# A change to a kernel

A Trainium2 kernel in raw Bass. Each change is traced through the code before it is run; then its result is given, and at the end why.

## The inputs

The reference program's inputs, by name, type and shape:

~~~text
x: float32 [8192, 128]
adj: int32 [8192, 8192]
L0_gnn_W: float32 [128, 128]
L0_gnn_a: float32 [256, 1]
L1_gnn_W: float32 [128, 128]
L1_gnn_a: float32 [64, 1]
L1_gnn_gamma: float32 [128]
L1_gnn_beta: float32 [128]
L2_gnn_W: float32 [128, 128]
L2_gnn_b: float32 [128]
L3_gnn_W_w: float32 [128, 128]
L3_gnn_W_b: float32 [128]
L3_gnn_a: float32 [256, 1]
~~~

## The kernel

This version passes the check below. Parts that the changes do not touch are left out, as marked.

~~~python
import concourse.bass as bass
from concourse import mybir
from contextlib import ExitStack
from math import exp
F32 = mybir.dt.float32
F16 = mybir.dt.float16
F8 = mybir.dt.float8e5
I32 = mybir.dt.int32
U8 = mybir.dt.uint8
U16 = mybir.dt.uint16
ALU = mybir.AluOpType
ACT = mybir.ActivationFunctionType
AX = mybir.AxisListType
RMAX = bass.bass_isa.ReduceOp.max
P = 128
BW = 2048
BANK = 512
SLOTS = 4
QR = 4
# ... lines 20 to 24 left out
BIT_EQ1 = 1
BIT_2_M7 = 13
# ... lines 27 to 39 stand in the diff
EB = 3
PROJECTIONS = 3
SPLIT = 4096.0
def graph_layers(nc, x, x_t, adj, w0, w0_t, a0, w1, gamma, beta, w2_t, b2, w3, w3_t, a3, b3, out):
    N, D = x.shape
    NT = N // P
    NB = N // BW
    BT = BW // P
    NQ = NT // SLOTS
    TURNS = NQ // QR
    BK = BW // BANK
    NG = -(-BT // GT)
    with ExitStack() as ctx:
        def sb(name, shape, dt):
            return ctx.enter_context(nc.sbuf_tensor(name, shape, dt))
# ... lines 55 to 60 left out
        w_row = sb("w_row", [P, N], F32)
# ... lines 62 to 64 left out
        prob = sb("prob", [P, SLOTS, BW], F32)
# ... lines 66 to 71 left out
        mask = prob[:, :, :].rearrange("p s w -> p (s w)").bitcast(F16).rearrange(
# ... lines 73 to 75 left out
        res = sb("res", [P, BT, D], F32)
        sq = sb("sq", [P, BW], F32)
        sq3 = sq[:, :].rearrange("p (t d) -> p t d", d=D)
        x_t_sb = [prob[:, 3, :], res[:, :, :].rearrange("p t d -> p (t d)"), sq[:, :], sums_t[:, :]]
        s1_wide = {layer: sb(f"s1_wide{layer}", [P, P], F32) for layer in (0, 3)}
# ... lines 81 to 87 stand in the diff
        fold_t = sb("fold_t", [P, P], F32)
        proj = [sb(f"proj{n}", [P, D + 1], F32) for n in range(4)]
        w_raw = sb("w_raw", [P, 4, D], F32)
        w_tr = [prob[:, 2, n * D:(n + 1) * D] for n in range(2)]
        gamma_b = sb("gamma_b", [P, D], F32)
        beta_b = sb("beta_b", [P, D], F32)
        a_cols = sb("a_cols", [P, 4], F32)
# ... lines 95 to 103 stand in the diff
        mean_b = sb("mean_b", [P, D], F32)
        t_wide = fold_t[:, :]
# ... lines 106 to 110 left out
        den = sb("den", [P, 4, BT], F32)
        s2_rel = den[:, :, :].rearrange("p a t -> p (a t)")
        stat = sb("stat", [P, 5, BT], F32)
# ... lines 114 to 119 stand in the diff
        weights_in = sem("weights_in")
        x_loaded = sem("x_loaded")
        x_t_in = [sem(f"x_t_in{n}") for n in range(4)]
        consts_ready = sem("consts_ready")
        fold_ready = sem("fold_ready")
# ... lines 125 to 136 left out
        out_stored = sem("out_stored")
        named = {}
        def of(layer, name):
            key = f"l{layer}_{name}"
            if key not in named:
                named[key] = sem(key)
            return named[key]
        LAYERS = (0, 1, 2, 3)
        ATTENTION = {0: 0.01, 3: 0.2}
        MEAN_ROWS = (0, 1, 3)
        LAYER_NORMS = {0: 1, 1: 2, 2: 1, 3: 1}
        def is_at(index, n):
            return isinstance(index, int) and index == n
        def kind(layer):
            return "attention" if layer in ATTENTION else "mask"
        def nothing():
            pass
        NOTHING = [nothing] * (QR * SLOTS)
        def at_places(layer, items):
            per_turn = PLACES_OF_TURN[kind(layer)]
            late = [[] for _ in range(max([place for place, _ in items] + [0]) // per_turn * per_turn + per_turn)]
# ... lines 158 to 166 stand in the diff
                for c in range(QR):
                    quad(ib, turn, c, late[c * per_quad:(c + 1) * per_quad])
            def one(ib, late):
                straight = len(late) // per_turn
                for turn in range(straight):
                    turn_of(ib, turn, late[turn * per_turn:(turn + 1) * per_turn])
                turn_ends = max(TURNS - 1 if peel_last else TURNS, straight)
                if turn_ends - straight > 1:
                    with eng.Fori(straight, turn_ends) as turn:
                        turn_of(ib, turn, NOTHING)
                else:
                    for turn in range(straight, turn_ends):
                        turn_of(ib, turn, NOTHING)
# ... lines 180 to 186 stand in the diff
        @block.sync
        def _(sp):
# ... lines 189 to 196 left out
            for n in range(NB):
                sp.dma_start(x_t_sb[n], x_t[:, n * BW:(n + 1) * BW]).then_inc(x_t_in[n], 16)
# ... lines 199 to 206 left out
            for layer in (1, 2, 3):
                for c in range(QR):
                    if layer == 1:
                        sp.wait_ge(of(0, "prob_ready"), NB * NT - SLOTS + (c + 1))
                        sp.wait_ge(adj_coded, NB * NT - SLOTS + (c + 1))
# ... lines 212 to 226 left out
                        sp.dma_start(quad_u8[:, c, :, :], code_quads[turn * QR + c])\
                            .then_inc(of(layer, f"code_in{c}"), 16)
# ... lines 229 to 240 stand in the diff
                pool.wait_ge(of(layer, "smax_ready"), 1)
                nc.gpsimd.partition_all_reduce(s_max[:, 1:2], s_max[:, 0:1], P, RMAX).then_inc(of(layer, "s_all"), 1)
        @block.scalar
        def _(act):
# ... lines 245 to 252 stand in the diff
                    .then_inc(of(layer, "exps_ready"), 1)
            def first_rows(g):
                act.wait_ge(of(0, "row_ready"), g + 1)
                src = acc[:, g, :] if g < BK else small[:, :]
# ... lines 257 to 264 stand in the diff
                act.wait_ge(of(layer, "prob_used"), count)
                src = x_in if layer == 0 else x_cur
                nc.scalar.activation(xs[:, k, 1:D], src[:, j, 1:D], ACT.Identity, scale=v_nat[:, j],
                                     bias=v_mean[:, j]).then_inc(of(layer, "xs_ready"), 1)
                nc.scalar.copy(xs[:, k, 0:1], v_nat[:, j]).then_inc(of(layer, "xs_ready"), 1)
            def take_sums(layer, ib):
                if layer in ATTENTION:
                    act.wait_ge(of(layer, "prob_used"), ib * NT + (NT + SLOTS))
# ... lines 273 to 277 left out
            def pieces(layer, ib):
                norms = LAYER_NORMS[layer]
                def deviations(n, tiles):
                    act.wait_ge(of(layer, "means_ready"), ib * norms + (n + 1))
                    for t in tiles:
                        ins = nc.scalar.activation(sq3[:, t, :], res[:, t, :], ACT.Square, bias=stat[:, 0, t:t + 1],
# ... lines 284 to 286 left out
                    ins.then_inc(of(layer, "squared"), 1)
                    act.wait_ge(of(layer, "squared"), ib * norms + (n + 1))
                    nc.scalar.activation(stat[:, 2, :], stat[:, 1, :], ACT.Sqrt, scale=1.0 / D, bias=eps_c[:, 0:1])\
                        .then_inc(of(layer, "std_ready"), 1)
                def normalize(n, tiles):
                    act.wait_ge(of(layer, "scales_ready"), ib * norms + (n + 1))
                    to_x = layer == 0 or (layer == 1 and n == 1)
                    for t in tiles:
                        to = x_cur[:, bass.ds(ib * BT + t, 1), :].rearrange("p a d -> p (a d)") if to_x else res[:, t, :]
                        ins = nc.scalar.activation(to, res[:, t, :], ACT.Identity, scale=stat[:, 3, t:t + 1],
                                                   bias=stat[:, 4, t:t + 1])
                    if tiles[-1] == BT - 1:
# ... lines 299 to 316 stand in the diff
                    nc.scalar.activation(parts[layer + 1][:, bass.ds(ib, 1), 0, :, 1:D].rearrange("p b t d -> p (b t) d"),
                                         x_cur[:, bass.ds(ib * BT, BT), 1:D],
# ... lines 319 to 321 left out
                for n in range(norms):
                    late[f"deviations_{n}a"] = lambda n=n: deviations(n, upper)
# ... lines 324 to 330 stand in the diff
                for k in range(SLOTS):
                    step = ib * NT + q * SLOTS + k
                    j = bass.ds(q * SLOTS + k, 1)
                    if layer == 0:
                        act.wait_ge(adj_in[k], (ib * NQ + q) * 16 + 16)
                        act.wait_ge(code_stored[k], (ib * NQ + q) * 16 + 16)
                    stationary(layer, j, k, step + 1)
                    if layer == 0:
                        nc.scalar.activation(code_f8[:, k, :].rearrange("p (a h) -> p h a", h=2),
                                             adj_sb[:, k, :].rearrange("p (h a) -> p h a", h=2), ACT.Exp,
                                             scale=CODE_SCALE, bias=code_bias[:, 0:1], saturate=False)\
                            .then_inc(adj_coded, 1)
                        act.wait_ge(adj_coded, step + 1)
                        act.dma_start(code_dram[step], code[:, k, :]).then_inc(code_stored[k], 16)
                    else:
                        if k == 0 and c == 0 and is_at(turn, 0) and is_at(ib, 0):
                            act.wait_ge(of(3, "row_capped"), 1)
                        elif k == 0 and c == 0 and is_at(turn, 0):
                            act.wait_ge(of(3, "row_capped"), ib + 1)
                        nc.scalar.activation(prob[:, k, :], w_row[:, bass.ds(ib * BW, BW)], ACT.Relu,
                                             scale=r_nat[:, j], bias=minus_1[:, 0:1]).then_inc(of(3, "t_ready"), 1)
                    if k == 1 and c == 0 and is_at(turn, 0) and not is_at(ib, 0):
                        take_sums(layer, ib - 1)
                    late[k]()
            def mask_quad(layer, ib, turn, c, late):
                if c == 0 and is_at(turn, 0) and not is_at(ib, 0):
# ... lines 357 to 363 stand in the diff
                if layer in ATTENTION:
                    exps(layer)
                    if layer == 0:
                        for g in range(BK):
                            first_rows(g)
# ... lines 369 to 386 stand in the diff
            count = [0]
            def link(ins):
                count[0] += 1
# ... lines 390 to 396 stand in the diff
                nc.vector.memset(fold_t[0:1, :], -1.0).then_inc(fold_ready, 1)
                nc.vector.memset(proj[0][:, 0:1], -1.0).then_inc(fold_ready, 1)
                dve.wait_ge(fold_ready, 4)
                nc.vector.memset(fold_t[0:1, 0:1], 0.0).then_inc(fold_ready, 1)
                nc.vector.memset(proj[0][0:1, 0:1], 0.0).then_inc(fold_ready, 1)
                for n in range(4):
# ... lines 403 to 408 stand in the diff
                link(nc.vector.tensor_copy(proj[3][:, 0:D], epi[0][:, 2 * D:3 * D]))
                link(nc.vector.tensor_copy(proj[2][0:1, 0:D], b2_row[:, :]))
                link(nc.vector.tensor_copy(proj[3][0:1, 0:D], b3_b[0:1, :]))
                nc.vector.tensor_scalar(s1_wide[0][:, :], ones[:, :], epi[1][:, 0:1], None, ALU.mult)\
# ... lines 413 to 419 stand in the diff
            def first_s():
                for ib in range(NB):
                    dve.wait_ge(s0_ready, ib + 1)
                    nc.vector.tensor_copy(s_nat[:, ib * BT:(ib + 1) * BT, :], SNAT).then_inc(s0_used, 1)
            def add_h(n):
                if n == 0:
                    dve.wait_ge(x_loaded, 16)
                dve.wait_ge(h_ready, n + 1)
                nc.vector.tensor_tensor(x_cur[:, 4 * n:4 * n + 4, :], epi[n % EB][:, :].rearrange("p (t d) -> p t d", d=D),
                                        x_in[:, 4 * n:4 * n + 4, :], ALU.add).then_inc(h_used, 1)
# ... lines 430 to 447 stand in the diff
                                        ALU.min).then_inc(of(layer, "row_capped"), 1)
            def attention_rows(layer):
                al = ATTENTION[layer]
# ... lines 451 to 457 stand in the diff
                    for n in range(BK):
                        add_h(n)
# ... lines 460 to 467 left out
                if layer == 0:
                    nc.vector.scalar_tensor_tensor(v_mean[:, :], v_nat[:, :], -1.0, s_nat[:, :, 1], ALU.mult,
                                                   ALU.mult).then_inc(of(layer, "bias_ready"), 1)
# ... lines 471 to 477 stand in the diff
                norms = LAYER_NORMS[layer]
                def mark(ins):
                    done[0] += 1
                    ins.then_inc(of(layer, "chain"), 1)
                def tie(ins):
                    mark(ins)
                    dve.wait_ge(of(layer, "chain"), ib * CHAIN[layer] + done[0])
                def residual(groups):
                    t0, t1 = groups[0] * GT, min(groups[-1] * GT + GT, BT)
                    for g in groups:
                        dve.wait_ge(of(layer, "proj_ready"), ib * NG + (g + 1))
# ... lines 489 to 492 left out
                    dve.wait_ge(of(layer, "chain"), ib * CHAIN[layer] + done[0])
# ... lines 494 to 499 left out
                    if groups[0] == 0:
                        if layer == 3:
                            dve.wait_ge(out_stored, ib * 16 + 16)
                        else:
                            dve.wait_ge(of(layer, "x_stored"), ib + 1)
                    for g in groups:
                        for t in range(g * GT, min(g * GT + GT, BT)):
                            k = t - g * GT
                            src = epi[g % EB][:, k * (D + 1):k * (D + 1) + D]
                            if layer == 1:
                                ins = nc.vector.tensor_scalar(res[:, t, :], src, den[:, 3, t:t + 1], None, ALU.mult)
                            else:
                                ins = nc.vector.scalar_tensor_tensor(
# ... lines 513 to 524 stand in the diff
                    tie(nc.vector.tensor_reduce(stat[:, 4, :], res[:, :, :], AX.X, ALU.add))
                    nc.vector.tensor_scalar(stat[:, 0, :], stat[:, 4, :], -1.0 / D, None, ALU.mult)\
                        .then_inc(of(layer, "means_ready"), 1)
                def scales(n):
                    dve.wait_ge(of(layer, "std_ready"), ib * norms + (n + 1))
                    tie(nc.vector.reciprocal(stat[:, 3, :], stat[:, 2, :]))
                    nc.vector.tensor_tensor(stat[:, 4, :], stat[:, 3, :], stat[:, 0, :], ALU.mult)\
                        .then_inc(of(layer, "scales_ready"), 1)
                def own_norm():
                    dve.wait_ge(of(layer, "normed"), ib + 1)
                    tie(nc.vector.tensor_tensor(res[:, :, :], res[:, :, :],
                                                gamma_b[:, :].unsqueeze(1).to_broadcast([P, BT, D]), ALU.mult))
# ... lines 537 to 552 stand in the diff
                    hi_lo = parts[layer + 1][:, bass.ds(ib, 1), :, :, :].rearrange("p b h t d -> p (b h) t d")
                    for h in range(2):
                        nc.vector.tensor_scalar(hi_lo[:, h, :, 0:1], ones[:, 0:BT].unsqueeze(2), 1.0 - h, None, ALU.mult)
                    nc.vector.scalar_tensor_tensor(hi_lo[:, 1, :, 1:D], x_cur[:, bass.ds(ib * BT, BT), 1:D], SPLIT,
                                                   hi_lo[:, 0, :, 1:D], ALU.mult, ALU.subtract)\
# ... lines 558 to 567 stand in the diff
            def adjacency_quad(ib, turn, c, late):
                q = turn * QR + c
                for pair in range(0, SLOTS, 2):
                    step = ib * NT + q * SLOTS + pair
                    for k in range(pair, pair + 2):
# ... lines 573 to 576 left out
                        nc.vector.tensor_scalar(prob[:, k, :], w_row[:, bass.ds(ib * BW, BW)], r_nat[:, j],
                                                1.0, ALU.mult, ALU.max).then_inc(of(0, "t_ready"), 1)
                    for k in range(pair, pair + 2):
                        dve.wait_ge(of(0, "t_ready"), step + (k - pair + 1))
                        dve.wait_ge(adj_in[k], (ib * NQ + q) * 16 + 16)
                        nc.vector.scalar_tensor_tensor(prob[:, k, :], adj_sb[:, k, :], 0.0, prob[:, k, :],
                                                       ALU.is_gt, ALU.mult).then_inc(of(0, "prob_ready"), 1)
# ... lines 584 to 600 left out
            def attention_quad(ib, turn, c, late):
                q = turn * QR + c
                codes_in(3, ib, turn, c)
                nc.vector.tensor_scalar(quad_u16[:, c, :, :], quad_u16[:, c, :, :], 0x101 << BIT_GT0, None,
                                        ALU.bitwise_and).then_inc(of(3, "mask_ready"), 1)
                dve.wait_ge(of(3, "mask_ready"), ib * NQ + q + 1)
                for k in range(SLOTS):
                    dve.wait_ge(of(3, "t_ready"), ib * NT + q * SLOTS + (k + 1))
                    halves = prob[:, k, :].rearrange("p (h a) -> p h a", h=2)
                    nc.vector.scalar_tensor_tensor(halves, halves, 1.0,
                                                   quad_u8[:, c, k, :].rearrange("p (a h) -> p h a", h=2),
                                                   ALU.add, ALU.mult).then_inc(of(3, "prob_ready"), 1)
                    late[k]()
            prepare_weights()
            first_s()
            for layer in LAYERS:
                if layer == 3:
# ... lines 618 to 647 stand in the diff
                pe.wait_ge(s1_wide_ready, 1)
                if g >= BK:
                    pe.wait_ge(s0_used, NB)
                    pe.wait_ge(of(0, "row_exps"), g)
                b = g % BK
                nc.tensor.matmul(acc[:, b, :] if g < BK else small[:, :], s1_wide[0][:, :],
                                 x_t_sb[g // BK][:, b * BANK:(b + 1) * BANK], start=True, stop=True)\
                    .then_inc(of(0, "row_ready"), 1)
            def first_s():
                for ib in range(NB):
# ... lines 658 to 663 left out
                    for t in range(BT):
                        mm = nc.tensor.matmul(SNAT[:, t, :], x_t_sb[ib][:, t * P:(t + 1) * P], sv0[:, :],
                                              start=True, stop=True)
                    mm.then_inc(s0_ready, 1)
            def h_products(n):
                if n >= EB:
                    pe.wait_ge(h_used, n - EB + 1)
                for k in range(4):
                    t = n % BK * 4 + k
# ... lines 673 to 700 stand in the diff
                            k = t - g * GT
# ... lines 702 to 729 stand in the diff
                first, last = is_at(turn, 0) and c == 0, is_at(turn, TURNS - 1) and c == QR - 1
# ... lines 731 to 734 left out
                for k in range(SLOTS):
# ... lines 736 to 740 left out
                    for h in range(1 if layer in ATTENTION else 2):
                        for b in range(BK):
                            if start and h == 0:
                                pe.wait_ge(of(layer, "sums_ready"), ib * BK + (b + 1))
                            if layer in ATTENTION:
                                mm = nc.tensor.matmul(acc[:, b, :], xs[:, k, :], prob[:, k, b * BANK:(b + 1) * BANK],
                                                      start=start, stop=stop)
                            else:
                                w = parts[layer][:, bass.ds(turn, 1), h, c * SLOTS + k, :].rearrange("p a d -> p (a d)")
                                mm = nc.tensor.matmul(acc[:, b, :], w, mask[:, c % MR, k, b * BANK:(b + 1) * BANK],
                                                      start=start and h == 0, stop=stop and h == 1)
                    if layer in ATTENTION:
                        mm.then_inc(of(layer, "prob_used"), 1)
                    elif k == SLOTS - 1:
                        mm.then_inc(quad_used, 1)
# ... lines 756 to 763 left out
            for layer in LAYERS:
                if layer in ATTENTION:
                    pe.sem_inc(of(layer, "prob_used"), SLOTS)
                elif layer == 1:
                    pe.sem_inc(quad_used, MR)
                if layer:
                    pe.wait_ge(of(layer - 1, "sums_ready"), NB * BK + BK)
# ... lines 771 to 792 stand in the diff
    "adj": lambda i: i["adj"].T.reshape(i["adj"].shape[1] // P, P, i["adj"].shape[0] // BW, BW)
# ... lines 794 to 817 left out
~~~

## The check

Each version is built for the chip and then run in the instruction-level simulator with its race detector on. The run must end, and the outputs must be finite and agree with the reference within bounds. A version can fail by a data race, a semaphore race, a deadlock, NaN or inf, wrong values, a read of memory that it has not written, or a refusal by the build. The simulator fills memory that was never written with NaN and refuses most reads of bytes that still belong to an earlier tile.

## Change 1, to the kernel above

~~~diff
--- before.py
+++ after.py
@@ -27,13 +27,19 @@
 MR = 2
 PLACES = {
     "attention": {"project_1": 0, "project_2": 3, "project_3": 6, "residual_1": 4, "residual_2": 7,
-                  "residual_3": 10, "mean_rows": 13, "means_0": 16, "deviations_0a": 17, "deviations_0b": 18,
-                  "scales_0": 21, "normalize_0a": 22, "normalize_0b": 23, "put": 27, "finish": 27, "split": 29},
+                  "residual_3": 10, "mean_rows_a": 12, "mean_rows_b": 14, "means_0": 16, "deviations_0a": 17,
+                  "deviations_0b": 19, "scales_0": 22, "normalize_0a": 23, "normalize_0b": 25, "store": 27,
+                  "finish_0": 28, "split": 30},
     "mask": {"project_1": 0, "project_2": 2, "project_3": 4, "residual_1": 4, "residual_2": 6,
-             "residual_3": 8, "mean_rows": 9, "means_0": 10, "deviations_0a": 11, "deviations_0b": 11,
-             "scales_0": 13, "normalize_0a": 14, "normalize_0b": 14, "own_norm": 16, "means_1": 17,
-             "deviations_1a": 17, "deviations_1b": 17, "scales_1": 20, "normalize_1a": 21,
-             "normalize_1b": 21, "put": 15, "next_s": 14, "finish": 23, "split": 23},
+             "residual_3": 8, "mean_rows_a": 9, "mean_rows_b": 9, "means_0": 10, "deviations_0a": 11,
+             "deviations_0b": 11, "scales_0": 13, "normalize_0a": 14, "normalize_0b": 14, "own_norm": 16,
+             "means_1": 17, "deviations_1a": 17, "deviations_1b": 17, "scales_1": 20, "normalize_1a": 21,
+             "normalize_1b": 21, "put": 15, "s2": 16, "turn": 14, "turned": 17, "s1_rows": 18, "s1_stored": 19,
+             "finish_0": 17, "finish_1": 23, "split": 23},
+    "tail": {"put": 0, "turn": 0, "turned": 4, "s1_rows": 4, "s1_stored": 8, "finish_0": 6},
+    "mean_0": {"mean": 17, "mean_copied": 22},
+    "mean_1": {"column": 17, "column_copied": 22, "mean": 19, "mean_copied": 23},
+    "mean_3": {"column": 10, "column_copied": 15, "mean": 14, "mean_copied": 19},
 }
 PLACES_OF_TURN = {"attention": QR * SLOTS, "mask": QR * SLOTS // 2}
 GT = 3
@@ -81,7 +87,7 @@
         xs = sb("xs", [P, SLOTS, D], F32)
         ident = sb("ident", [P, P], F32)
         ones = sb("ones", [P, P], F32)
-        inv_n = sb("inv_n", [P, P], F32)
+        s2_row = sb("s2_row", [P, D], F32)
         eps_c = sb("eps_c", [P, 1], F32)
         minus_1 = sb("minus_1", [P, 1], F32)
         code_bias = sb("code_bias", [P, 1], F32)
@@ -95,9 +101,9 @@
         b3_col = sb("b3_col", [P, 1], F32)
         b2_row = sb("b2_row", [1, D], F32)
         b3_wide = prob[:, 2, 2 * D:3 * D]
+        a2_wide = prob[:, 2, 3 * D:4 * D]
         b3_b = sb("b3_b", [P, D], F32)
         sv0 = sb("sv0", [P, 2], F32)
-        sv3 = sb("sv3", [P, 1], F32)
         c3 = sb("c3", [P, 1], F32)
         s_nat = sb("s_nat", [P, NT, 2], F32)
         x_part = sb("x_part", [P, NB, D], F32)
@@ -114,6 +120,7 @@
         acc = ctx.enter_context(nc.psum_tensor("acc", [P, BK, BANK], F32))
         epi = [ctx.enter_context(nc.psum_tensor(f"epi{n}", [P, BANK], F32)) for n in range(EB)]
         small = ctx.enter_context(nc.psum_tensor("small", [P, BANK], F32))
+        banks = [e[:, :] for e in epi] + [small[:, :]]
         SNAT = small[:, 16:16 + 2 * BT].rearrange("p (t c) -> p t c", c=2)
         MEAN = small[:, 128:256]
         COL = small[:, 256:257]
@@ -158,9 +165,15 @@
             for place, piece in items:
                 late[place].append(piece)
             return [(lambda those=those: [piece() for piece in those]) for those in late]
+        def items(where, pieces):
+            return [(PLACES[where][name], piece) for name, piece in pieces.items() if name in PLACES[where]]
         def placed(layer, pieces):
-            return at_places(layer, [(PLACES[kind(layer)][name], piece) for name, piece in pieces.items()])
-        def blocks(eng, layer, quad, first_late, after_first, pieces, peel_last=False):
+            return at_places(layer, items(kind(layer), pieces))
+        def run(pieces, but=()):
+            for name, piece in pieces.items():
+                if name not in but:
+                    piece()
+        def blocks(eng, layer, quad, first_late, pieces, peel_last=False):
             per_turn = PLACES_OF_TURN[kind(layer)]
             per_quad = per_turn // QR
             def turn_of(ib, turn, late):
@@ -180,7 +193,6 @@
                 for turn in range(turn_ends, TURNS):
                     turn_of(ib, turn, NOTHING)
             one(0, first_late)
-            after_first()
             with eng.Fori(1, NB) as ib:
                 one(ib, placed(layer, pieces(ib - 1)))
         block = ctx.enter_context(nc.Block())
@@ -229,12 +241,11 @@
         @block.gpsimd
         def _(pool):
             nc.gpsimd.memset(ones[:, :], 1.0).then_inc(consts_ready, 1)
-            nc.gpsimd.memset(inv_n[:, :], 1.0 / N).then_inc(consts_ready, 1)
             nc.gpsimd.memset(eps_c[:, :], EPS).then_inc(consts_ready, 1)
             nc.gpsimd.memset(minus_1[:, :], -1.0).then_inc(consts_ready, 1)
             nc.gpsimd.memset(code_bias[:, :], CODE_BIAS).then_inc(consts_ready, 1)
             nc.gpsimd.memset(ident[:, :], 0.0).then_inc(consts_ready, 1)
-            pool.wait_ge(consts_ready, 6)
+            pool.wait_ge(consts_ready, 5)
             nc.gpsimd.affine_select(out=ident[:, :], in_=ident[:, :], compare_op=ALU.not_equal, fill=1.0, base=0,
                                     pattern=[[-1, P]], channel_multiplier=1).then_inc(consts_ready, 1)
             for layer in ATTENTION:
@@ -245,8 +256,6 @@
             def exps(layer):
                 al = ATTENTION[layer]
                 act.wait_ge(of(layer, "logs_ready"), 1)
-                if layer:
-                    act.wait_ge(of(layer - 1, "x_stored"), NB + 1)
                 nc.scalar.activation(r_nat[:, :], s2_rel, ACT.Exp, scale=1.0 - al)\
                     .then_inc(of(layer, "exps_ready"), 1)
                 nc.scalar.activation(v_nat[:, :], s2_rel, ACT.Exp, scale=al)\
@@ -257,8 +266,7 @@
                 nc.scalar.activation(w_row[:, g * BANK:(g + 1) * BANK], src, ACT.Exp, scale=1.0 - ATTENTION[0],
                                      bias=w_bias[:, 0:1]).then_inc(of(0, "row_exps"), 1)
             def last_rows(ib):
-                if ib == 0:
-                    act.wait_ge(of(3, "s1_copied"), NB * BK + EB)
+                act.wait_ge(of(3, "s1_copied"), (ib + 2) * BK)
                 nc.scalar.activation(w_row[:, ib * BW:(ib + 1) * BW], w_row[:, ib * BW:(ib + 1) * BW], ACT.Exp,
                                      scale=1.0 - ATTENTION[3], bias=w_bias[:, 0:1]).then_inc(of(3, "row_exps"), BK)
             def stationary(layer, j, k, count):
@@ -299,18 +307,21 @@
                         ins.then_inc(of(layer, "x_stored" if to_x else "normed"), 1)
                 def put_result():
                     act.wait_ge(of(layer, "normed"), ib + 1)
-                    if layer == 3:
-                        act.dma_start(out.rearrange("(b t p) d -> b p t d", p=P, t=BT)[ib], res[:, :, :])\
-                            .then_inc(out_stored, 16)
-                        return
                     nc.scalar.copy(x_cur[:, bass.ds(ib * BT, BT), :], res[:, :, :]).then_inc(of(layer, "x_stored"), 1)
+                def store():
+                    act.wait_ge(of(layer, "normed"), ib + 1)
+                    act.dma_start(out.rearrange("(b t p) d -> b p t d", p=P, t=BT)[ib], res[:, :, :])\
+                        .then_inc(out_stored, 16)
+                def turned():
+                    act.wait_ge(of(2, "s2_summed"), ib + 1)
                     for g in range(BK):
                         act.wait_ge(of(layer, "tr_ready"), ib * BK + (g + 1))
-                        nc.scalar.copy(sq[:, g * BANK:(g + 1) * BANK], epi[g % EB][:, :])\
+                        nc.scalar.copy(sq[:, g * BANK:(g + 1) * BANK], banks[g])\
                             .then_inc(of(layer, "tr_copied"), 1)
+                def s1_stored():
                     for g in range(BK):
                         act.wait_ge(of(3, "s1_ready"), ib * BK + (g + 1))
-                        nc.scalar.copy(w_row[:, bass.ds(ib * BW + g * BANK, BANK)], epi[g % EB][:, :])\
+                        nc.scalar.copy(w_row[:, bass.ds(ib * BW + g * BANK, BANK)], banks[g])\
                             .then_inc(of(3, "s1_copied"), 1)
                 def split():
                     act.wait_ge(of(layer, "x_stored"), ib + 2)
@@ -324,7 +335,10 @@
                     late[f"deviations_{n}b"] = lambda n=n: deviations(n, lower)
                     late[f"normalize_{n}a"] = lambda n=n: normalize(n, upper)
                     late[f"normalize_{n}b"] = lambda n=n: normalize(n, lower)
-                late.update({"put": put_result} if layer > 1 else {"split": split})
+                if layer == 2:
+                    late.update(put=put_result, turned=turned, s1_stored=s1_stored)
+                else:
+                    late.update({"store": store} if layer == 3 else {"split": split})
                 return late
             def attention_quad(layer, ib, turn, c, late):
                 q = turn * QR + c
@@ -357,7 +371,7 @@
                     take_sums(layer, ib - 1)
                 late[0]()
                 late[1]()
-            act.wait_ge(consts_ready, 7)
+            act.wait_ge(consts_ready, 6)
             for k in range(SLOTS):
                 act.sem_inc(code_stored[k], 16)
             for layer in LAYERS:
@@ -369,18 +383,20 @@
                         late = at_places(0, [(g + 1, lambda g=g: first_rows(g)) for g in range(BK, NB * BK)])
                     else:
                         last_rows(0)
-                        late = at_places(3, [(4 * ib - 2, lambda ib=ib: last_rows(ib)) for ib in range(1, NB)])
+                        late = at_places(3, items("tail", last_of_2) + [
+                            (1, lambda: act.wait_ge(of(2, "x_stored"), NB + 1))] + [
+                            (4 * ib + 1, lambda ib=ib: last_rows(ib)) for ib in range(1, NB)])
                     act.wait_ge(of(layer, "bias_ready"), 1)
-                    blocks(act, layer, lambda ib, turn, c, late: attention_quad(layer, ib, turn, c, late), late, nothing,
+                    blocks(act, layer, lambda ib, turn, c, late: attention_quad(layer, ib, turn, c, late), late,
                            lambda ib: pieces(layer, ib))
                 else:
                     take_sums(layer - 1, NB - 1)
                     blocks(act, layer, lambda ib, turn, c, late: mask_quad(layer, ib, turn, c, late),
-                           placed(layer, pieces(layer - 1, NB - 1)), nothing, lambda ib: pieces(layer, ib))
+                           placed(layer, pieces(layer - 1, NB - 1)), lambda ib: pieces(layer, ib))
                 if layer >= 2:
                     take_sums(layer, NB - 1)
-                    for piece in pieces(layer, NB - 1).values():
-                        piece()
+                    last_of_2 = pieces(layer, NB - 1)
+                    run(last_of_2, but=PLACES["tail"])
             act.wait_ge(out_stored, 16 * NB + 16)
         @block.vector
         def _(dve):
@@ -390,7 +406,7 @@
                 ins.then_inc(dve_chain, 1)
                 dve.wait_ge(dve_chain, count[0])
             def prepare_weights():
-                dve.wait_ge(consts_ready, 7)
+                dve.wait_ge(consts_ready, 6)
                 nc.vector.tensor_copy(fold_t[:, :], ident[:, :]).then_inc(fold_ready, 1)
                 nc.vector.tensor_copy(proj[0][:, 0:D], ident[:, :]).then_inc(fold_ready, 1)
                 dve.wait_ge(fold_ready, 2)
@@ -403,6 +419,7 @@
                     link(nc.vector.tensor_copy(proj[n][:, D:D + 1], ident[:, 0:1]))
                 dve.wait_ge(weights_in, 16 * 13)
                 nc.vector.tensor_scalar(b3_wide, ones[:, :], b3_col[:, 0:1], None, ALU.mult).then_inc(fold_ready, 1)
+                nc.vector.tensor_scalar(a2_wide, ones[:, :], a_cols[:, 3:4], None, ALU.mult).then_inc(fold_ready, 1)
                 dve.wait_ge(fold_products, 1)
                 link(nc.vector.tensor_scalar(proj[1][:, 0:D], epi[0][:, 0:D], 1.0 / SPLIT, None, ALU.mult))
                 link(nc.vector.tensor_scalar(proj[2][:, 0:D], epi[0][:, D:2 * D], 1.0 / SPLIT, None, ALU.mult))
@@ -413,7 +430,7 @@
                     .then_inc(s1_wide_ready, 1)
                 link(nc.vector.memset(sv0[:, 1:2], 1.0 / D))
                 link(nc.vector.tensor_copy(sv0[:, 0:1], epi[1][:, 1:2]))
-                link(nc.vector.tensor_copy(sv3[:, :], epi[1][:, 3:4]))
+                link(nc.vector.tensor_copy(s2_row[:, :], epi[1][:, D:2 * D]))
                 nc.vector.tensor_scalar(s1_wide[3][:, :], ones[:, :], epi[1][:, 2:3], None, ALU.mult)\
                     .then_inc(s1_wide_ready, 1)
                 nc.vector.tensor_reduce(c3[:, :], epi[1][:, 4:6], AX.X, ALU.add).then_inc(weights_ready, 1)
@@ -430,18 +447,23 @@
             def sum_x(ib):
                 nc.vector.tensor_reduce(x_part[:, ib, :], x_in[:, ib * BT:(ib + 1) * BT, :].rearrange("p t d -> p d t"),
                                         AX.X, ALU.add).then_inc(of(0, "sum_ready"), 1)
-            def mean_copy(layer):
-                if layer:
+            def mean_pieces(layer):
+                def column_copied():
                     dve.wait_ge(of(layer, "col_ready"), 1)
-                    nc.vector.tensor_scalar(t_wide, ones[:, :], COL, None, ALU.mult)\
+                    nc.vector.tensor_scalar(t_wide, ones[:, :], COL, 1.0 / N, ALU.mult, ALU.mult)\
                         .then_inc(of(layer, "col_copied"), 1)
-                dve.wait_ge(of(layer, "mean_product"), 1)
-                if layer == 3:
-                    ins = nc.vector.tensor_tensor(mean_b[:, :], MEAN, b3_b[:, :], ALU.add)
-                else:
-                    ins = nc.vector.tensor_copy(mean_b[:, :], MEAN)
-                ins.then_inc(of(layer, "mean_ready"), 1)
-                dve.wait_ge(of(layer, "mean_ready"), 1)
+                def mean_copied():
+                    dve.wait_ge(of(layer, "mean_product"), 1)
+                    if layer == 3:
+                        ins = nc.vector.tensor_tensor(mean_b[:, :], MEAN, b3_b[:, :], ALU.add)
+                    elif layer == 1:
+                        ins = nc.vector.tensor_copy(mean_b[:, :], MEAN)
+                    else:
+                        ins = nc.vector.tensor_scalar(mean_b[:, :], MEAN, 1.0 / N, None, ALU.mult)
+                    ins.then_inc(of(layer, "mean_ready"), 1)
+                    dve.wait_ge(of(layer, "mean_ready"), 1)
+                return {"column_copied": column_copied, "mean_copied": mean_copied} if layer \
+                    else {"mean_copied": mean_copied}
             def cap_row(layer, ib):
                 dve.wait_ge(of(layer, "row_exps"), (ib + 1) * BK)
                 nc.vector.tensor_scalar(w_row[:, ib * BW:(ib + 1) * BW], w_row[:, ib * BW:(ib + 1) * BW], exp(CAP), None,
@@ -451,7 +473,7 @@
                 if layer == 0:
                     dve.wait_ge(s0_used, NB)
                 else:
-                    dve.wait_ge(of(2, "s_copied"), NB + 1)
+                    dve.wait_ge(of(2, "s2_summed"), NB)
                 nc.vector.tensor_reduce(s_max[:, 0:1], s_nat[:, :, 0], AX.X, ALU.max)\
                     .then_inc(of(layer, "smax_ready"), 1)
                 if layer == 0:
@@ -471,7 +493,7 @@
                 else:
                     nc.vector.memset(v_mean[:, :], 0.0).then_inc(of(layer, "bias_ready"), 1)
                 cap_row(layer, 0)
-            CHAIN = {0: 19, 1: 24, 2: 11, 3: 19}
+            CHAIN = {0: 19, 1: 24, 2: 12, 3: 19}
             def pieces(layer, ib):
                 done = [0]
                 mean_rows = layer in MEAN_ROWS
@@ -513,12 +535,12 @@
                                     res[:, t, :], src, den[:, 3, t:t + 1],
                                     x_cur[:, bass.ds(ib * BT + t, 1), :].rearrange("p a d -> p (a d)"), ALU.mult, ALU.add)
                         ins.then_inc(of(layer, "proj_read"), 1)
-                def take_mean():
-                    if mean_rows:
-                        dve.wait_ge(of(layer, "proj_read"), ib * NG + (NG + EB))
-                        tie(nc.vector.tensor_tensor(sq3, den[:, 1, :].unsqueeze(2).to_broadcast([P, BT, D]),
-                                                    mean_b[:, :].unsqueeze(1).to_broadcast([P, BT, D]), ALU.mult))
-                        tie(nc.vector.tensor_tensor(res[:, :, :], res[:, :, :], sq3, ALU.add))
+                def take_mean_a():
+                    dve.wait_ge(of(layer, "proj_read"), ib * NG + (NG + EB))
+                    tie(nc.vector.tensor_tensor(sq3, den[:, 1, :].unsqueeze(2).to_broadcast([P, BT, D]),
+                                                mean_b[:, :].unsqueeze(1).to_broadcast([P, BT, D]), ALU.mult))
+                def take_mean_b():
+                    tie(nc.vector.tensor_tensor(res[:, :, :], res[:, :, :], sq3, ALU.add))
                 def means(n):
                     if n == 0:
                         dve.wait_ge(of(layer, "proj_read"), ib * NG + (NG + EB))
@@ -537,16 +559,18 @@
                     tie(nc.vector.tensor_tensor(res[:, :, :], res[:, :, :],
                                                 beta_b[:, :].unsqueeze(1).to_broadcast([P, BT, D]), ALU.add))
                     tie(nc.vector.tensor_tensor(res[:, :, :], res[:, :, :], x_cur[:, bass.ds(ib * BT, BT), :], ALU.add))
+                def next_s2():
+                    dve.wait_ge(of(2, "normed"), ib + 1)
+                    tie(nc.vector.tensor_tensor(sq3, res[:, :, :], s2_row[:, :].unsqueeze(1).to_broadcast([P, BT, D]),
+                                                ALU.mult))
+                    nc.vector.tensor_reduce(s_nat[:, bass.ds(ib * BT, BT), 0:1].rearrange("p t a -> p (t a)"), sq3, AX.X,
+                                            ALU.add).then_inc(of(2, "s2_summed"), 1)
                 def finish():
                     if layer + 1 in MEAN_ROWS:
                         dve.wait_ge(of(layer, "x_stored"), ib + 2)
                         nc.vector.tensor_reduce(x_part[:, bass.ds(ib, 1), :].rearrange("p a d -> p (a d)"),
                                                 x_cur[:, bass.ds(ib * BT, BT), :].rearrange("p t d -> p d t"),
                                                 AX.X, ALU.add).then_inc(of(layer + 1, "sum_ready"), 1)
-                    if layer == 2:
-                        dve.wait_ge(of(layer, "s_ready"), ib + 1)
-                        nc.vector.tensor_copy(s_nat[:, bass.ds(ib * BT, BT), 0:1], SNAT[:, :, 0:1])\
-                            .then_inc(of(layer, "s_copied"), 1)
                     assert done[0] == CHAIN[layer], (layer, done[0])
                 def split():
                     dve.wait_ge(of(layer + 1, "hi_ready"), ib + 1)
@@ -558,10 +582,14 @@
                         .then_inc(of(layer + 1, "lo_ready"), 1)
                 late = {f"residual_{n + 1}": lambda n=n: residual(range(n * NG // PROJECTIONS, (n + 1) * NG // PROJECTIONS))
                         for n in range(PROJECTIONS)}
-                late.update(mean_rows=take_mean, means_0=lambda: means(0), scales_0=lambda: scales(0))
+                if mean_rows:
+                    late.update(mean_rows_a=take_mean_a, mean_rows_b=take_mean_b)
+                late.update(means_0=lambda: means(0), scales_0=lambda: scales(0))
                 if norms == 2:
                     late.update(own_norm=own_norm, means_1=lambda: means(1), scales_1=lambda: scales(1))
-                late["finish"] = finish
+                if layer == 2:
+                    late["s2"] = next_s2
+                late[f"finish_{norms - 1}"] = finish
                 if layer < 2:
                     late["split"] = split
                 return late
@@ -618,30 +646,35 @@
                     dve.sem_inc(out_stored, 16)
                 else:
                     dve.sem_inc(of(layer, "x_stored"), 1)
-                after_first = (lambda: mean_copy(layer)) if layer in MEAN_ROWS else nothing
+                means_late = items(f"mean_{layer}", mean_pieces(layer)) if layer in MEAN_ROWS else []
                 if layer in ATTENTION:
                     attention_rows(layer)
-                    caps = [(8 + 4 * ib if layer == 0 else 4 * ib, lambda ib=ib: cap_row(layer, ib)) for ib in range(1, NB)]
+                    late = [(8 + 4 * ib if layer == 0 else 5 * ib + 1, lambda ib=ib: cap_row(layer, ib))
+                            for ib in range(1, NB)]
                     if layer == 0:
-                        caps += [(n, lambda n=n: sum_x(n) if n < NB else add_h(n)) for n in range(NT // 4)]
-                    blocks(dve, layer, adjacency_quad if layer == 0 else attention_quad, at_places(layer, caps),
-                           after_first, lambda ib: pieces(layer, ib))
-                else:
+                        late += [(n, lambda n=n: sum_x(n) if n < NB else add_h(n)) for n in range(NT // 4)]
+                    else:
+                        late += items("tail", last_of_2)
+                    blocks(dve, layer, adjacency_quad if layer == 0 else attention_quad,
+                           at_places(layer, late + means_late), lambda ib: pieces(layer, ib))
+                else:
+                    late = items("mask", pieces(layer - 1, NB - 1)) + means_late
                     blocks(dve, layer, lambda ib, turn, c, late: mask_quad(layer, ib, turn, c, late),
-                           placed(layer, pieces(layer - 1, NB - 1)), after_first, lambda ib: pieces(layer, ib))
+                           at_places(layer, late), lambda ib: pieces(layer, ib))
                 if layer >= 2:
-                    for piece in pieces(layer, NB - 1).values():
-                        piece()
+                    last_of_2 = pieces(layer, NB - 1)
+                    run(last_of_2, but=PLACES["tail"])
         @block.tensor
         def _(pe):
             def prepare_weights():
                 pe.wait_ge(weights_in, 16 * 13)
-                pe.wait_ge(fold_ready, 7)
+                pe.wait_ge(fold_ready, 8)
                 for n in range(3):
                     nc.tensor.matmul(epi[0][:, n * D:(n + 1) * D], fold_t[:, :], w_raw[:, n + 1, :], start=True, stop=True)
                 nc.tensor.matmul(epi[1][:, 0:2], w_tr[0], a_cols[:, 0:2], start=True, stop=True)
                 nc.tensor.matmul(epi[1][:, 2:4], w_tr[1], a_cols[:, 2:4], start=True, stop=True)
-                nc.tensor.matmul(epi[1][:, 4:6], b3_wide, a_cols[:, 2:4], start=True, stop=True)\
+                nc.tensor.matmul(epi[1][:, 4:6], b3_wide, a_cols[:, 2:4], start=True, stop=True)
+                nc.tensor.matmul(epi[1][:, D:2 * D], a2_wide, w_tr[1], start=True, stop=True)\
                     .then_inc(fold_products, 1)
                 pe.wait_ge(weights_ready, 1)
             def row_product(g):
@@ -673,28 +706,31 @@
                     mm = nc.tensor.matmul(epi[n % EB][:, k * D:(k + 1) * D], x_t_sb[n // BK][:, t * P:(t + 1) * P],
                                           w_raw[:, 0, :], start=True, stop=True)
                 mm.then_inc(h_ready, 1)
-            def mean_products(layer):
-                pe.wait_ge(of(layer, "sum_ready"), NB)
-                if layer == 0:
-                    pe.wait_ge(of(0, "row_exps"), NB * BK)
+            def mean_pieces(layer):
+                def column():
+                    pe.wait_ge(of(layer, "sum_ready"), NB)
+                    if layer == 3:
+                        pe.wait_ge(of(3, "s1_copied"), NB * BK + BK)
                     for b in range(NB):
-                        mm = nc.tensor.matmul(MEAN, inv_n[:, :], x_part[:, b, :], start=(b == 0), stop=(b == NB - 1))
-                    mm.then_inc(of(0, "mean_product"), 1)
-                    return
-                if layer == 3:
-                    pe.wait_ge(of(layer - 1, "s_copied"), NB + 1)
-                for b in range(NB):
-                    mm = nc.tensor.matmul(COL, x_part[:, b, :], inv_n[:, 0:1], start=(b == 0), stop=(b == NB - 1))
-                mm.then_inc(of(layer, "col_ready"), 1)
-                pe.wait_ge(of(layer, "col_copied"), 1)
-                nc.tensor.matmul(MEAN, t_wide, w_raw[:, layer, :], start=True, stop=True)\
-                    .then_inc(of(layer, "mean_product"), 1)
+                        mm = nc.tensor.matmul(COL, x_part[:, b, :], ones[:, 0:1], start=(b == 0), stop=(b == NB - 1))
+                    mm.then_inc(of(layer, "col_ready"), 1)
+                def mean():
+                    if layer == 0:
+                        pe.wait_ge(of(0, "sum_ready"), NB)
+                        pe.wait_ge(of(0, "row_exps"), NB * BK)
+                        for b in range(NB):
+                            mm = nc.tensor.matmul(MEAN, ones[:, :], x_part[:, b, :], start=(b == 0), stop=(b == NB - 1))
+                    else:
+                        pe.wait_ge(of(layer, "col_copied"), 1)
+                        mm = nc.tensor.matmul(MEAN, t_wide, w_raw[:, layer, :], start=True, stop=True)
+                    mm.then_inc(of(layer, "mean_product"), 1)
+                return {"column": column, "mean": mean} if layer else {"mean": mean}
             def pieces(layer, ib):
                 def project(groups):
                     if groups[0] == 0:
                         pe.wait_ge(of(layer, "sums_ready"), ib * BK + 2 * BK)
                         if layer == 2:
-                            pe.wait_ge(of(3, "s1_copied"), ib * BK + EB)
+                            pe.wait_ge(of(3, "s1_copied"), ib * BK + BK)
                     for g in groups:
                         pe.wait_ge(of(layer, "proj_read"), ib * NG + (g + 1))
                         for t in range(g * GT, min(g * GT + GT, BT)):
@@ -702,28 +738,21 @@
                             mm = nc.tensor.matmul(epi[g % EB][:, k * (D + 1):(k + 1) * (D + 1)],
                                                   sums_t[:, t * P:(t + 1) * P], proj[layer][:, :], start=True, stop=True)
                         mm.then_inc(of(layer, "proj_ready"), 1)
-                def next_s():
+                def turn():
                     pe.wait_ge(of(layer, "normed"), ib + 1)
                     for g in range(BK):
-                        if g >= EB:
-                            pe.wait_ge(of(layer, "tr_copied"), ib * BK + (g - EB + 1))
                         for k in range(4):
-                            mm = nc.tensor.transpose(epi[g % EB][:, k * P:(k + 1) * P], res[:, g * 4 + k, :], ident[:, :])
+                            mm = nc.tensor.transpose(banks[g][:, k * P:(k + 1) * P], res[:, g * 4 + k, :], ident[:, :])
                         mm.then_inc(of(layer, "tr_ready"), 1)
+                def s1_rows():
                     pe.wait_ge(of(layer, "tr_copied"), ib * BK + BK)
-                    pe.wait_ge(of(2, "s_copied"), ib + 1)
-                    for t in range(BT):
-                        mm = nc.tensor.matmul(SNAT[:, t, 0:1], sq[:, t * P:(t + 1) * P], sv3[:, :], start=True, stop=True)
-                    mm.then_inc(of(layer, "s_ready"), 1)
                     for g in range(BK):
-                        if g >= EB:
-                            pe.wait_ge(of(3, "s1_copied"), ib * BK + (g + 1))
-                        nc.tensor.matmul(epi[g % EB][:, :], s1_wide[3][:, :], sq[:, g * BANK:(g + 1) * BANK],
+                        nc.tensor.matmul(banks[g], s1_wide[3][:, :], sq[:, g * BANK:(g + 1) * BANK],
                                          start=True, stop=True).then_inc(of(3, "s1_ready"), 1)
                 late = {f"project_{n + 1}": lambda n=n: project(range(n * NG // PROJECTIONS, (n + 1) * NG // PROJECTIONS))
                         for n in range(PROJECTIONS)}
                 if layer == 2:
-                    late["next_s"] = next_s
+                    late.update(turn=turn, s1_rows=s1_rows)
                 return late
             def quad(layer, ib, turn, c, late):
                 q = turn * QR + c
@@ -771,22 +800,20 @@
                 pe.sem_inc(of(layer, "proj_read"), EB)
                 pe.sem_inc(of(layer, "sums_ready"), BK)
                 if layer == 2:
-                    pe.sem_inc(of(2, "s_copied"), 1)
-                    pe.sem_inc(of(3, "s1_copied"), EB)
+                    pe.sem_inc(of(3, "s1_copied"), BK)
+                means_late = items(f"mean_{layer}", mean_pieces(layer)) if layer in MEAN_ROWS else []
                 if layer == 0:
                     pe.wait_ge(of(0, "row_exps"), BK)
-                    late = at_places(0, [(g - BK + 1, lambda g=g: (h_products(g), row_product(g)))
-                                         for g in range(BK, NB * BK)])
+                    late = [(g - BK + 1, lambda g=g: (h_products(g), row_product(g))) for g in range(BK, NB * BK)]
                 elif layer < 3:
-                    late = placed(layer, pieces(layer - 1, NB - 1))
-                else:
-                    late = NOTHING
-                blocks(pe, layer, lambda ib, turn, c, late: quad(layer, ib, turn, c, late), late,
-                       (lambda: mean_products(layer)) if layer in MEAN_ROWS else nothing,
-                       lambda ib: pieces(layer, ib), peel_last=True)
+                    late = items("mask", pieces(layer - 1, NB - 1))
+                else:
+                    late = items("tail", last_of_2)
+                blocks(pe, layer, lambda ib, turn, c, late: quad(layer, ib, turn, c, late),
+                       at_places(layer, late + means_late), lambda ib: pieces(layer, ib), peel_last=True)
                 if layer >= 2:
-                    for piece in pieces(layer, NB - 1).values():
-                        piece()
+                    last_of_2 = pieces(layer, NB - 1)
+                    run(last_of_2, but=PLACES["tail"])
 _LAYOUT = {
     "x": lambda i: i["x"],
     "x_t": lambda i: i["x"].T,
~~~

### Trace

1. Hunks in order.
 - PLACES: `mean_rows` becomes a/b, `put` gains `store`, `next_s` becomes `s2`, `turn`, `turned`, `s1_rows`, `s1_stored`; new tables `tail`, `mean_0/1/3`.
 - `inv_n` goes, `s2_row` [P,128] F32 comes; `sv3` goes; `a2_wide` = `prob[:, 2, 3D:4D]`.
 - `banks` = three `epi` banks plus `small`.
 - `items`, `run` added; `after_first` removed from `blocks`.
 - Pool: one memset fewer, `consts_ready` 5 and then 6.
 - ACT: `exps` loses its `x_stored` wait; `last_rows` waits `s1_copied`; `put_result` split into `put`, `store`, `turned`, `s1_stored`.
 - DVE: a2 row, mean pieces, `next_s2`, `CHAIN[2]` 12.
 - PE: weight row product, mean pieces, `turn`, `s1_rows`, initial `s1_copied` BK.

2. Sizes. `x_t_sb` has four entries, one for each `n in range(NB)`, so NB=4, N=8192, NT=64, BT=16, BK=4, NQ=16, TURNS=4, NG=6. D=128, since MEAN spans 128:256. PSUM: acc 4 + epi 3 + small 1 = 8 banks, unchanged. SBUF swaps 512 bytes for 512 and loses `sv3`.

3. Startup counts. Memsets of ones, eps, minus_1, code_bias, ident give 5, the select makes 6; ACT and DVE wait 6. `fold_ready`: two copies, two memsets, two memsets, b3_wide and a2_wide make 8; PE waits 8. `.then_inc(fold_products, 1)` sits on the new last matmul. Every count agrees.

4. Is `s2_row` the right row? `matmul(epi[1][:, D:2 * D], a2_wide, w_tr[1])` computes `lhsT.T @ rhs`: each output row is sum_k a_cols[k,3]·w_tr1[k,j], the old `sv3` laid along the free dimension on all partitions. Columns 128:256 of epi[1] are clear of 0:6. Its `first_mm` clears bits and not data, as the Trainium skill's PSUM page states, and nothing accumulates there. DVE copies it before `weights_ready`, so the later h products cannot overwrite it first.

5. Mean scaling. Layer 0: ones-product sum, then `1.0 / N` on the copy. Layers 1 and 3: COL is a raw sum, and `ones * COL * 1/N` goes to `t_wide`. One pointer scalar and one immediate, one tensor input in SBUF: legal. Layer 3 adds `b3_b`. Values equal the old ones.

6. Does layer 0's moved mean stall? PE place 17 waits `row_exps` 16 and `sum_ready` 4. ACT's last `first_rows` (g=15) is at place 16; it needs PE's row product from place 12. ACT step 16 needs `prob_used` 17, of which 4 are initial, so PE steps 0..12. DVE sums are at places 0..3. DVE reads MEAN at 22. No cycle. `small` is free since `row_exps` 16 covers its last read. `at_places` yields 32 entries, two straight turns.

7. Layer 1 mean. `pieces(0, 3)` gives `finish_0` at 17 on DVE, giving `sum_ready(1)`=4; PE column at 17 is quad 8. DVE `column_copied` at 22 is quad 11; PE `mean` at 19 is quad 9 and waits for it. Question: does DVE at quad 11 need PE's quad 9? The mask ring has MR=2, so mask 11 plausibly needs quad 9's `quad_used`. That increment is on the k==3 matmul. Place 19 is odd, the second piece of quad 9. If the piece is called after k==3, the increment is already issued and DVE proceeds; if called earlier in the quad, it would be a deadlock. The calling lines (756 to 763) are left out, but they follow the matmul and its increment, which fits a call after it. No failure is shown.

8. Layer 2, a middle block (ib=1, working on block 1's pieces in block 2). `normed` from ACT at 14; PE `turn` at 14 waits it; DVE `s2` at 16 writes `sq3`, ties the multiply through `chain`, reduces, increments `s2_summed`. ACT `turned` at 17 waits `s2_summed` before writing `sq`, so DVE's read is finished. PE `s1_rows` at 18 waits `tr_copied` ib*4+4, then reuses the banks. ACT `s1_stored` at 19. All waits point to earlier places.

9. Are `sq`, `res` and the banks reused too early? The next `project` waits `s1_copied` ib*BK+BK: with 4 initial, ib=0 needs 4, ib=1 needs 8, ib=3 needs 16. Thus all four banks, `small` included, are drained before the next turn, since `turn` follows `project` on PE. The next write of `res` is `residual`, which waits `proj_ready`, after that PE wait; the old transposes and the `sq` matmuls are complete by then. Within `turn` PE fills bank g+1 while ACT copies bank g: different banks.

10. `next_s2` output: `s_nat[:, bass.ds(...), 0:1].rearrange("p t a -> p (t a)")` is 16 elements at stride 2, with a trailing size-1 dim. Does grouping accept it? The stationary view `parts[layer][:, bass.ds(turn, 1), h, c * SLOTS + k, :]` groups a size-1 dim whose stride also does not match. That is an outer dim, so a small doubt about the builder remains. CHAIN: one extra `tie` makes 11 into 12; the two halves of mean rows keep the old two ties.

11. Tail. `run(last_of_2, but=PLACES["tail"])` on DVE runs residuals, means, scales, s2; `finish_0` is left for place 6. ACT leaves `put` 0, `turned` 4, `s1_stored` 8. PE leaves `turn` 0, `s1_rows` 4. DVE `attention_rows(3)` waits `s2_summed` 4, all its own. ACT `last_rows(0)` waits 8 = 4 + block 0's 4, already copied. PE place 4 needs ACT place 4, whose step needs `prob_used` 5, PE step 0. ACT place 8 needs PE place 4. DVE place 6 needs ACT's `put` at 0. PE column at 10 needs `s1_copied` 20 and `sum_ready` 4. Mean at 14 needs DVE place 15, whose step needs PE only through step 11. All close.
 In layer 3's own `run`, skipped `finish_0` has only the assertion, and `store` is not in the tail, so the output is stored.

12. `exps` dropped the x wait: could ACT read unfinished `x_cur`? Steps 0 and 1 read tiles 0 and 1. Those were written by `put` of block 0; DVE `residual` of block 1 waited `x_stored` 2, and ACT followed through `means_ready`. Block 3's tiles come after the place-1 wait for 5. `last_rows(ib)` at 5, 9, 13 waits 12, 16, 20; the last copy is at 8. `cap_row` at 6, 11, 16 follows each. `s1_copied` has two incrementing engines, but PE's initial 4 precedes the matmuls that ACT's increments need.

13. `x_part` and `mean_b` reuse: layer 0's finishes come after DVE waited `mean_product`; layer 1 rewrites `mean_b` at 23, after the last layer 0 read at 9. COL and MEAN of layer 3 enter `small` only after `s1_copied` 20.

14. Weighing. No certain fault was found. The riskiest new access is the use of `small` as a fourth turning bank, closed by `pe.wait_ge(of(3, "s1_copied"), NB * BK + BK)` and by the wait in `project`. Remaining doubts are the place of the late call on PE in a mask quad and the grouped view in step 10. The forecast is a pass.

Verdict before the run: it passes the check (chance of passing: 80 in 100).

### Result

The version passed the check.

## Why change 1 passed

A near version deadlocked:

~~~text
DeadlockException: Deadlock detected!
simulate(): machine quiescent with 53 timeline(s) still parked — deadlock:
  core 0 I-12134: parked on SemWait { wait: SyncWait { sync_type: semaphore, id: 132, ant_name: Some("l1_mask_ready"), wait_mode: sem_ge_reg, wait_value: None, wait_reg: Some("SP_tmp_182") }, receive_overhead_ns: 0 }
  core 0 I-2251: parked on SemWait { wait: SyncWait { sync_type: semaphore, id: 121, ant_name: Some("quad_used"), wait_mode: sem_ge_reg, wait_value: None, wait_reg: Some("Activation_tmp_2248") }, receive_overhead_ns: 8 }
[cut]
~~~

From that version to this one:

~~~diff
--- before.py
+++ after.py
@@ -30,5 +30,5 @@
                   "residual_3": 10, "mean_rows_a": 12, "mean_rows_b": 14, "means_0": 16, "deviations_0a": 17,
                   "deviations_0b": 19, "scales_0": 22, "normalize_0a": 23, "normalize_0b": 25, "store": 27,
-                  "finish": 28, "split": 30},
+                  "finish_0": 28, "split": 30},
     "mask": {"project_1": 0, "project_2": 2, "project_3": 4, "residual_1": 4, "residual_2": 6,
              "residual_3": 8, "mean_rows_a": 9, "mean_rows_b": 9, "means_0": 10, "deviations_0a": 11,
@@ -36,6 +36,6 @@
              "means_1": 17, "deviations_1a": 17, "deviations_1b": 17, "scales_1": 20, "normalize_1a": 21,
              "normalize_1b": 21, "put": 15, "s2": 16, "turn": 14, "turned": 17, "s1_rows": 18, "s1_stored": 19,
-             "finish": 23, "split": 23},
-    "tail": {"put": 0, "turn": 0, "turned": 4, "s1_rows": 4, "s1_stored": 8, "finish": 6},
+             "finish_0": 17, "finish_1": 23, "split": 23},
+    "tail": {"put": 0, "turn": 0, "turned": 4, "s1_rows": 4, "s1_stored": 8, "finish_0": 6},
     "mean_0": {"mean": 17, "mean_copied": 22},
     "mean_1": {"column": 17, "column_copied": 22, "mean": 19, "mean_copied": 23},
@@ -590,5 +590,5 @@
                 if layer == 2:
                     late["s2"] = next_s2
-                late["finish"] = finish
+                late[f"finish_{norms - 1}"] = finish
                 if layer < 2:
                     late["split"] = split
~~~

The easiest place to break is layer 1's first block on DVE, which carries both `pieces(0, 3)` and layer 1's mean pieces. PE's `column` at 17 runs `pe.wait_ge(of(layer, "sum_ready"), NB)`, with NB 4. The fourth increment comes from DVE's `finish` for layer 0. DVE itself waits for the column at 22: `dve.wait_ge(of(layer, "col_ready"), 1)`. So `finish` must run before 22 on DVE. `late[f"finish_{norms - 1}"] = finish` gives a layer with one norm the name `finish_0`, which the mask table puts at 17. Layer 1, with two norms, keeps 23 through `finish_1`.

In the near version the one `finish` stood at 23. DVE could not reach 22: its mask of quad 11 waits for the `quad_used` of PE's quad 9, PE stopped at 17, in quad 8, for a sum due at DVE's 23, and so neither could finish on any schedule. The message names `l1_mask_ready`, which DVE would give SP, and `quad_used`, which PE would give ACT. Both are waits on the two stalled engines; the DVE and PE lines are cut, so the places where those two stop are read from the code and not from the message.

The kernel before the change ran the mean through `after_first`, after every late piece of block 0, so place 23 did no harm there. The rule is in the code: an engine runs its late pieces in order of place.

On a chip. No chip run of this version is shown, and a pass in the simulator leaves that open.

The trace in hindsight. The forecast was right. Step 7 decided it: it lists `finish_0` at 17, the column at 17 and its copy at 22, though it spends its question on the mask ring, and step 14 ranks the use of `small` as the riskiest access instead.

Step 8 is false in "All waits point to earlier places": `turn` stands at 14 on PE and waits for `normed`, which ACT's `normalize_0b` gives at 14, the same place on another engine.

Step 7's call after k==3 rested on left-out lines; the pass shows that this exchange does not deadlock in the simulator, and it settles step 10's doubt about the grouped view.

To carry over. When a block-end exchange between two engines is spread into numbered late pieces, check for each wait that the piece feeding the other engine comes earlier on the waiting engine's own list, separately for each layer that shares the table.
